# A change to a kernel

A Trainium2 kernel in raw Bass. Each change is traced through the code before it is run; then its result is given, and at the end why.

## The inputs

From the reference program:

~~~python
kernel_name = 'mk_gnn_preln_d2_gnn_r64_35de19'
~~~

The reference program's inputs, by name, type and shape:

~~~text
x: float32 [50000, 128]
src: int32 [25000]
dst: int32 [25000]
edge_attr_128: float32 [25000, 128]
L0_gnn_W_l: float32 [128, 128]
L0_gnn_W_r: float32 [128, 128]
L1_gnn_W1: float32 [256, 128]
L1_gnn_b1: float32 [128]
L1_gnn_g1: float32 [128]
L1_gnn_be1: float32 [128]
L1_gnn_W2: float32 [128, 128]
L1_gnn_b2: float32 [128]
L1_gnn_g2: float32 [128]
L1_gnn_be2: float32 [128]
L1_gnn_W3: float32 [128, 128]
L1_gnn_b3: float32 [128]
~~~

## The kernel

This version passes the check below. Parts that the changes do not touch are left out, as marked.

~~~python
from contextlib import ExitStack
import concourse.bass as bass
from concourse import mybir
P = 128
ROWS = 4
GROUP = P * ROWS
CHUNKS = 2 * ROWS
ROUND = 2 * GROUP
def this(sem, par, i, inc=1):
    return sem[par], (i + 1) * inc
def two_ago(sem, par, i, inc=1):
    return sem[par], i * inc
def last(sem, par, i, inc=1):
    return sem[1 - par], (i + par) * inc
def gnn_layers(nc, x, src, dst, edge_attr, WlT, WrT, W1, b1, g1, be1, W2, b2, g2, be2, W3, b3, out):
    fp32 = mybir.dt.float32
    fp16 = mybir.dt.float16
    i32 = mybir.dt.int32
    u32 = mybir.dt.uint32
    ALU = mybir.AluOpType
    ACT = mybir.ActivationFunctionType
    N, D = x.shape
    E = src.shape[0]
    EPS = 1e-5
    ACT_A = 4
    RF = N // ROUND
    IT = RF // 2
    NODE_TAIL = [P, (N - RF * ROUND - GROUP) // ROWS]
    EDGE_TAIL = (E - RF * GROUP) // ROWS
    assert RF % 2 == 0 and E // GROUP == RF and GROUP + NODE_TAIL[1] * ROWS == N - RF * ROUND
    assert EDGE_TAIL * ROWS == E - RF * GROUP and 0 < EDGE_TAIL <= P and 0 < NODE_TAIL[1] <= P
    KEPT = 16
    KEPT_LATER = 21
    assert 3 <= KEPT < KEPT_LATER <= IT - 3
    ACC_ROWS = 3 * P * -(-(N + GROUP) // (3 * P))
    ZPARTS = 12
    ZREP = 4
    ZCOLS = ACC_ROWS * D // P // IT // ZREP
    assert ZCOLS * IT * ZREP * P == ACC_ROWS * D and IT == 2 * ZPARTS
    COLS = (RF + 1) * CHUNKS
    def node_rows(t):
        full = t[0:RF * ROUND, :].rearrange("(r n p j) d -> r p n (j d)", n=2, p=P, j=ROWS)
        a = t[RF * ROUND:RF * ROUND + GROUP, :].rearrange("(p j) d -> p (j d)", j=ROWS)
        b = t[RF * ROUND + GROUP:N, :].rearrange("(p j) d -> p (j d)", j=ROWS)
        return full, (a, b)
    def edge_cols(t):
        return (t[0:RF * GROUP].rearrange("(r p j) -> r p j", p=P, j=ROWS),
                t[RF * GROUP:E].rearrange("(p j) -> p j", j=ROWS))
    acc1 = nc.dram_tensor("acc1", (ACC_ROWS, D), fp32).ap()
    acc2 = nc.dram_tensor("acc2", (ACC_ROWS, D), fp32).ap()
    y_dram = nc.dram_tensor("y_dram", (N, D), fp32).ap()
    x1_dram = nc.dram_tensor("x1_dram", (N, D), fp32).ap()
    z_dram = nc.dram_tensor("z_dram", (RF - 2 * KEPT + 1, P, ROUND), fp32).ap()
    zz_dram = nc.dram_tensor("zz_dram", (RF - 2 * KEPT_LATER + 1, P, ROUND), fp32).ap()
    zy_dram = nc.dram_tensor("zy_dram", (RF - 2 * KEPT_LATER + 1, P, ROUND), fp32).ap()
    x_v, y_v, x1_v, out_v = (node_rows(t) for t in (x, y_dram, x1_dram, out))
# ... lines 57 to 60 left out
    ea_v = (edge_attr[0:RF * GROUP, :].rearrange("(r p j) d -> r p (j d)", p=P, j=ROWS),
            edge_attr[RF * GROUP:E, :].rearrange("(p j) d -> p (j d)", j=ROWS))
    acc1_z = acc1.rearrange("(p r) d -> p (r d)", p=P).rearrange("p (k a c) -> k p a c", k=ZPARTS, c=ZCOLS)
    acc2_z = acc2.rearrange("(p r) d -> p (r d)", p=P).rearrange("p (k a c) -> k p a c", k=IT, c=ZCOLS)
    def column(t):
        return t.rearrange("(p a) -> p a", a=1)
    ctx = ExitStack()
    with ctx:
        def sb(name, shape, dt=fp32):
            return ctx.enter_context(nc.sbuf_tensor(name, shape, dt))
        def sem(name):
            return ctx.enter_context(nc.semaphore(name))
        def pair(name):
            return [sem(f"{name}_{k}") for k in range(2)]
        wl = sb("wl", [P, D]); wr = sb("wr", [P, D]); w1a = sb("w1a", [P, D]); w1b = sb("w1b", [P, D])
# ... lines 76 to 82 left out
        zeros = sb("zeros", [P, ZCOLS])
        dump = sb("dump", [P, ROWS])
        dst_tab = sb("dst_tab", [P, RF + 1, 4, ROWS])
        src_tab = sb("src_tab", [P, RF + 1, 2, ROWS])
        rdeg = sb("rdeg", [P, COLS])
        xin = sb("xin", [P, 2, CHUNKS, D])
# ... lines 89 to 105 left out
        aux = part([P, 2, CHUNKS, D])
        table_ints = aux[:, :, :, :].rearrange("p a c d -> p (a c d)").bitcast(i32)
        IC = (RF + 1) * ROWS
        raw = table_ints[:, 0:2 * IC].rearrange("p (k c) -> p k c", k=2)
        ints = table_ints[:, 2 * IC:4 * IC].rearrange("p (k c) -> p k c", k=2)
        res = sb("res", [P, 2, CHUNKS, D])
        hT = sb("hT", [P, 2, CHUNKS, P])
        rows = part([P, 2, ROWS, D])
        hE = part([P, 2, ROWS, D])
# ... lines 115 to 123 left out
        cols = part([P, 2, 4, ROWS])
# ... lines 125 to 135 left out
        ps = ctx.enter_context(nc.psum_tensor("ps", [P, 8, 512], fp32))
        psR = ps[:, 0:2, :].rearrange("p b (j c) -> p (b j) c", c=P)
        psQ = ps[:, 2:4, :].rearrange("p b (j c) -> p (b j) c", c=P)
# ... lines 139 to 150 left out
        s_zero2 = sem("acc2_zeroed")
        s_turn = sem("pool_turn")
        s_eps = sem("eps_set")
        def phase(tag, names):
            return {k: pair(f"{tag}_{k}") for k in names.split()}
        common = ("row_loaded rows_loaded mv_ready sd_ready normed act_normed nm_ready targets transposed "
                  "relu product summed sum_copied v_ready v_copied added stored")
        A = phase("a", common + " x_loaded icol_loaded h_ready")
        H = phase("h", "ready used")
        B = phase("b", common + " y_loaded a_loaded z_copied z_stored")
        C = phase("c", "loaded z_loaded transposed added silu stats stored")
        F = phase("f", "z_loaded product silu stats stored")
        G = phase("g", "x_loaded z_loaded scaled product done stored")
        s_sc1 = pair("acc1_scattered")
# ... lines 165 to 171 left out
        def pieces(tail):
            return [(slice(0, ROWS), NODE_TAIL[0]), (slice(ROWS, CHUNKS), NODE_TAIL[1])] if tail else \
                [(slice(0, CHUNKS), P)]
        def chunk_parts(tail):
            return [(c, NODE_TAIL[c // ROWS] if tail else P) for c in range(CHUNKS)]
        def edge_parts(tail):
            return EDGE_TAIL if tail else P
        def flat(t, par, c, p):
            return t[0:p, par, c, :].rearrange("p c d -> p (c d)")
        def rounds(eng, body, lo=0, hi=IT):
            if hi > lo:
                for par in range(2):
                    body(lo, par, False)
            if hi > lo + 1:
                with eng.Fori(lo + 1, hi) as i:
                    for par in range(2):
                        body(i, par, False)
        def sweep(eng, body, kept_its):
            def fixed(r):
                return (r // 2, r % 2, r == RF, r // 2 >= kept_its) if 0 <= r <= RF else None
            def peeled(lo, hi):
                for r in range(lo, hi):
                    body(fixed(r - 1), fixed(r), fixed(r + 1))
            def loop(lo, hi, spill):
                with eng.Fori(lo, hi) as i:
                    body((i - 1, 1, False, spill), (i, 0, False, spill), (i, 1, False, spill))
                    body((i, 0, False, spill), (i, 1, False, spill), (i + 1, 0, False, spill))
            peeled(0, 4)
            loop(2, kept_its - 1, False)
            if kept_its + 3 < IT:
                peeled(2 * kept_its - 2, 2 * kept_its + 4)
                loop(kept_its + 2, IT - 1, True)
                peeled(2 * IT - 2, RF + 1)
            else:
                peeled(2 * kept_its - 2, RF + 1)
        def kept(i, par):
            return zT[:, 2 * i + par, :].rearrange("p (c q) -> p c q", q=P)
        def spill_store(eng, d, r, par, tail, sems):
            if tail:
                for c, p in ((slice(0, ROWS), NODE_TAIL[0]), (slice(ROWS, CHUNKS), NODE_TAIL[1])):
                    eng.dma_start(d[r].rearrange("f (c q) -> f c q", q=P)[:, c, 0:p], zs[:, par, c, 0:p])\
                        .then_inc(sems[par], 16)
            else:
                eng.dma_start(d[r], zs[:, par, :, :].rearrange("p c q -> p (c q)")).then_inc(sems[par], 16)
        @block.sync
        def _(sp):
# ... lines 218 to 223 left out
            for k, v in enumerate((dst_v, src_v)):
                sp.dma_start(raw[:, k, 0:RF * ROWS].rearrange("p (r j) -> p r j", j=ROWS),
                             v[0].rearrange("r p j -> p r j")).then_inc(s_idx, 16)
                sp.dma_start(raw[0:EDGE_TAIL, k, RF * ROWS:], v[1]).then_inc(s_idx, 16)
            def load_nodes(t, v, r, tail, sem):
                for n in range(2 if tail else 0):
                    p = NODE_TAIL[n]
                    sp.dma_start(t[0:p, n * ROWS:(n + 1) * ROWS, :].rearrange("p j d -> p (j d)"),
                                 v[1][n]).then_inc(sem, 16)
                if not tail:
                    sp.dma_start(t.rearrange("p (n j) d -> p n (j d)", n=2), v[0][r]).then_inc(sem, 16)
            def store_nodes(t, v, r, tail, sem):
                for n in range(2 if tail else 0):
                    p = NODE_TAIL[n]
                    sp.dma_start(v[1][n], t[0:p, n * ROWS:(n + 1) * ROWS, :].rearrange("p j d -> p (j d)"))\
                        .then_inc(sem, 16)
                if not tail:
                    sp.dma_start(v[0][r], t.rearrange("p (n j) d -> p n (j d)", n=2)).then_inc(sem, 16)
            def load_a(i, par, tail, spill):
                r = 2 * i + par
                sp.wait_ge(*two_ago(A["rows_loaded"], par, i, 64))
                dst_i, src_i = (dst[RF * GROUP:E], src_v[1]) if tail else (dst_row[r], src_v[0][r])
                p = EDGE_TAIL if tail else P
                sp.dma_start(icol[0:p, par, :], src_i.bitcast(u32)).then_inc(A["icol_loaded"][par], 16)
                sp.wait_ge(*two_ago(A["targets"], par, i))
                sp.dma_start(irow[:, par, 0:p * ROWS], dst_i.partition_broadcast(P))\
                    .then_inc(A["row_loaded"][par], 16)
                if spill:
                    sp.wait_ge(*two_ago(A["added"], par, i))
                    load_nodes(xin[:, par, :, :], x_v, r, tail, A["x_loaded"][par])
                else:
                    sp.wait_ge(*two_ago(A["mv_ready"], par, i))
                    load_nodes(kept(i, par), x_v, r, False, A["x_loaded"][par])
            def store_a(i, par, tail, spill):
                if par == 0 and not tail:
                    sp.dma_start(acc2_z[i], zeros[:, :].unsqueeze(1).broadcast_to([P, ZREP, ZCOLS]))\
                        .then_inc(s_zero2, 16)
                if spill:
                    sp.wait_ge(*this(A["added"], par, i))
                    store_nodes(res[:, par, :, :], y_v, 2 * i + par, tail, A["stored"][par])
            def stream(load, store, kept_its, first=lambda: None):
                load(0, 0, False, False)
                load(0, 1, False, False)
                first()
                with sp.Fori(0, kept_its - 1) as i:
                    for par in range(2):
                        store(i, par, False, False)
                        load(i + 1, par, False, False)
                for par in range(2):
                    store(kept_its - 1, par, False, False)
                    load(kept_its, par, False, True)
                with sp.Fori(kept_its, IT - 1) as i:
                    for par in range(2):
                        store(i, par, False, True)
                        load(i + 1, par, False, True)
                store(IT - 1, 0, False, True)
                load(IT, 0, True, True)
                store(IT - 1, 1, False, True)
                store(IT, 0, True, True)
            def all_stored(sems, kept_its):
                sp.wait_ge(sems[0], 16 * (IT - kept_its + 2))
                sp.wait_ge(sems[1], 16 * (IT - kept_its))
            def clear_acc1():
                sp.wait_ge(s_zeros, 1)
                for k in range(ZPARTS):
                    sp.dma_start(acc1_z[k], zeros[:, :].unsqueeze(1).broadcast_to([P, 2 * ZREP, ZCOLS]))\
                        .then_inc(s_zero1, 16)
            stream(load_a, store_a, KEPT, clear_acc1)
            def load_b(i, par, tail, spill):
                r = 2 * i + par
                src_i, ea = (src[RF * GROUP:E], ea_v[1]) if tail else (src_row[r], ea_v[0][r])
                p = EDGE_TAIL if tail else P
                sp.wait_ge(*two_ago(B["added"], par, i))
                load_nodes(aux[:, par, :, :], acc1_v, r, tail, B["a_loaded"][par])
                sp.wait_ge(*two_ago(B["targets"], par, i))
                sp.dma_start(irow[:, par, 0:p * ROWS], src_i.partition_broadcast(P))\
                    .then_inc(B["row_loaded"][par], 16)
                sp.wait_ge(*two_ago(B["summed"], par, i))
                sp.dma_start(rows[0:p, par, :, :].rearrange("p j d -> p (j d)"), ea)\
                    .then_inc(B["rows_loaded"][par], 16)
                if spill:
                    sp.wait_ge(*two_ago(B["transposed"], par, i))
                    load_nodes(xin[:, par, :, :], y_v, r, tail, B["y_loaded"][par])
            def store_b(i, par, tail, spill):
                sp.wait_ge(*this(B["added"], par, i))
                store_nodes(res[:, par, :, :], x1_v, 2 * i + par, tail, B["stored"][par])
            def spill_load(d, r, par, tail, sems):
                if tail:
                    for c, p in ((slice(0, ROWS), NODE_TAIL[0]), (slice(ROWS, CHUNKS), NODE_TAIL[1])):
                        sp.dma_start(zs[:, par, c, 0:p], d[r].rearrange("f (c q) -> f c q", q=P)[:, c, 0:p])\
                            .then_inc(sems[par], 16)
                else:
                    sp.dma_start(zs[:, par, :, :].rearrange("p c q -> p (c q)"), d[r]).then_inc(sems[par], 16)
            all_stored(A["stored"], KEPT)
            sp.wait_ge(*this(s_sc1, 0, IT, 64))
            sp.wait_ge(*this(s_sc1, 1, IT - 1, 64))
            sp.wait_ge(*this(A["transposed"], 0, IT))
            sp.wait_ge(*this(A["targets"], 0, IT))
            stream(load_b, store_b, KEPT)
            def load_c(i, par, tail, spill):
                r = 2 * i + par
                sp.wait_ge(*two_ago(C["transposed"], par, i))
                load_nodes(xin[:, par, :, :], acc2_v, r, tail, C["loaded"][par])
                if spill:
                    sp.wait_ge(C["stored"][par], (i - KEPT_LATER) * 16)
                    spill_load(z_dram, r - 2 * KEPT, par, tail, C["z_loaded"])
            def fetch_kept():
                for r in range(2 * KEPT, 2 * KEPT_LATER):
                    sp.dma_start(zT[:, r, :], z_dram[r - 2 * KEPT]).then_inc(s_fetched, 16)
# ... lines 333 to 337 left out
            def store_c(i, par, tail, spill):
                if spill:
                    sp.wait_ge(*this(C["silu"], par, i))
                    sp.wait_ge(*this(C["stats"], par, i))
                    spill_store(sp, zz_dram, 2 * (i - KEPT_LATER) + par, par, tail, C["stored"])
            stream(load_c, store_c, KEPT_LATER, fetch_kept)
            def load_f(i, par, tail, spill):
                if spill:
                    sp.wait_ge(F["stored"][par], (i - KEPT_LATER) * 16)
                    spill_load(zz_dram, 2 * (i - KEPT_LATER) + par, par, tail, F["z_loaded"])
            def store_f(i, par, tail, spill):
                if spill:
                    sp.wait_ge(*this(F["silu"], par, i))
                    sp.wait_ge(*this(F["stats"], par, i))
                    spill_store(sp, zy_dram, 2 * (i - KEPT_LATER) + par, par, tail, F["stored"])
            all_stored(C["stored"], KEPT_LATER)
            stream(load_f, store_f, KEPT_LATER)
            def load_g(i, par, tail, spill):
                sp.wait_ge(*two_ago(G["done"], par, i))
                load_nodes(xin[:, par, :, :], x1_v, 2 * i + par, tail, G["x_loaded"][par])
                if spill:
                    sp.wait_ge(*two_ago(G["product"], par, i))
                    spill_load(zy_dram, 2 * (i - KEPT_LATER) + par, par, tail, G["z_loaded"])
            def store_g(i, par, tail, spill):
                sp.wait_ge(*this(G["done"], par, i))
                store_nodes(res[:, par, :, :], out_v, 2 * i + par, tail, G["stored"][par])
# ... lines 364 to 368 left out
        def _(pool):
# ... lines 370 to 383 left out
            def hold(s, value):
                pool.wait_ge(s, value)
                pool.sem_inc(s_turn, 1)
            def gather(i, par, tail):
                p = edge_parts(tail)
                hold(*this(A["icol_loaded"], par, i, 16))
                hold(*two_ago(A["h_ready"], par, i))
                for j in range(ROWS):
                    pool.indirect_dma_start(
                        rows[0:p, par, j, :], None, x,
                        bass.IndirectOffsetOnAxis(ap=icol[0:p, par, j:j + 1], axis=0))\
                        .then_inc(A["rows_loaded"][par], 16)
            def scatter(ph, acc, s_sc, i, par, tail):
                p = edge_parts(tail)
                hold(*this(ph["v_copied"], par, i))
                hold(*this(ph["targets"], par, i))
                hold(*last(s_sc, par, i, 64))
                for j in range(ROWS):
                    pool.indirect_dma_start(
                        acc, bass.IndirectOffsetOnAxis(ap=target[0:p, par, j:j + 1], axis=0),
                        vrow[0:p, par, j, :], None, compute_op=ALU.add).then_inc(s_sc[par], 16)
            gather(0, 0, False)
            gather(0, 1, False)
            pool.wait_ge(s_zero1, 16 * ZPARTS)
            for par in range(2):
                gather(1, par, False)
# ... lines 410 to 415 left out
            scatter(A, acc1, s_sc1, IT - 1, 0, False)
            scatter(A, acc1, s_sc1, IT - 1, 1, False)
            scatter(A, acc1, s_sc1, IT, 0, True)
            pool.wait_ge(s_zero2, 16 * IT)
            rounds(pool, lambda i, par, tail: scatter(B, acc2, s_sc2, i, par, tail))
            scatter(B, acc2, s_sc2, IT, 0, True)
        @block.scalar
        def _(act):
            act.wait_ge(s_eps, 1)
            nc.scalar.activation(warm[:, :], eps[:, :], ACT.Sqrt)
            def root(ph, after):
                if after:
                    i, par = after[:2]
                    act.wait_ge(*this(ph["mv_ready"], par, i))
                    nc.scalar.activation(sd[:, par, :], mv[:, par, :, 1], ACT.Sqrt, bias=eps[:, :])\
                        .then_inc(ph["sd_ready"][par], 1)
            def normalise(ph, t, to, i, par, tail, chunks):
                act.wait_ge(*two_ago(ph["transposed"], par, i))
                for c, p in chunk_parts(tail)[:chunks]:
                    k = ROWS + c
                    ins = nc.scalar.activation(to[0:p, par, c, :], t[0:p, c, :], ACT.Identity,
                                               bias=nm[0:p, par, k:k + 1], scale=rs[0:p, par, k:k + 1])
                ins.then_inc(ph["act_normed"][par], 1)
            def relu(ph, i, par, tail):
                act.wait_ge(*this(ph["transposed"], par, i))
                act.wait_ge(*two_ago(ph["product"], par, i))
                for c, p in pieces(tail):
                    ins = nc.scalar.activation(hT[:, par, c, 0:p], psR[:, c, 0:p], ACT.Relu)
                ins.then_inc(ph["relu"][par], 1)
            def copy_sums(ph, i, par, tail):
                p = edge_parts(tail)
                act.wait_ge(*this(ph["summed"], par, i))
                act.wait_ge(*last(ph["v_ready"], par, i))
                nc.scalar.activation(sumT[:, :, 0:p], psA[:, :, 0:p], ACT.Copy)\
                    .then_inc(ph["sum_copied"][par], 1)
            def copy_v(ph, s_sc, i, par, tail):
                p = edge_parts(tail)
                act.wait_ge(*this(ph["v_ready"], par, i))
                act.wait_ge(*two_ago(s_sc, par, i, 64))
                nc.scalar.activation(vrow[0:p, par, :, :], psV[0:p, :, :], ACT.Copy).then_inc(ph["v_copied"][par], 1)
            def body_a(before, now, after):
                i, par, tail, spill = now
                p = edge_parts(tail)
                act.wait_ge(*this(A["nm_ready"], par, i))
                act.wait_ge(*two_ago(A["summed"], par, i))
                for j in range(ROWS):
                    ins = nc.scalar.activation(hE[0:p, par, j, :], rows[0:p, par, j, :], ACT.Relu,
                                               bias=nm[0:p, par, j:j + 1], scale=rs[0:p, par, j:j + 1])
                ins.then_inc(A["h_ready"][par], 1)
                normalise(A, xin[:, par, :, :] if spill else kept(i, par), aux, i, par, tail, ACT_A)
                relu(A, i, par, tail)
                root(A, after)
                copy_sums(A, i, par, tail)
                copy_v(A, s_sc1, i, par, tail)
            root(A, (0, 0))
            sweep(act, body_a, KEPT)
            def copy_z(i, par, tail, spill):
                act.wait_ge(*this(B["product"], par, i))
                for c, p in pieces(tail):
                    ins = nc.scalar.activation(z_of(i, par, c, p, spill), psQ[:, c, 0:p], ACT.Copy)
                ins.then_inc(B["z_copied"][par], 1)
                if spill:
                    act.wait_ge(*this(B["z_copied"], par, i))
                    spill_store(act, z_dram, 2 * (i - KEPT) + par, par, tail, B["z_stored"])
            def body_b(before, now, after):
                i, par, tail, spill = now
                act.wait_ge(*this(B["nm_ready"], par, i))
                normalise(B, res[:, par, :, :], xin, i, par, tail, CHUNKS)
                root(B, after)
                if before:
                    copy_z(*before)
                copy_sums(B, i, par, tail)
                if spill:
                    act.wait_ge(B["z_stored"][par], (i - KEPT) * 16)
                relu(B, i, par, tail)
                copy_v(B, s_sc2, i, par, tail)
            def z_of(i, par, c, p, spill):
                return zs[:, par, c, 0:p] if spill else kept(i, par)[:, c, 0:p]
# ... lines 494 to 497 left out
            def silu_c(spill):
                def body(i, par, tail):
                    act.wait_ge(*this(C["added"], par, i))
                    for c, p in pieces(tail):
                        t = z_of(i, par, c, p, spill)
                        ins = nc.scalar.activation(t, t, ACT.Silu, bias=vecs[:, 0:1])
                    ins.then_inc(C["silu"][par], 1)
                return body
# ... lines 506 to 509 left out
            def bn_root(k):
                act.wait_ge(s_bn[k], 1)
                nc.scalar.activation(bn[:, k, 2:3], bn[:, k, 1:2], ACT.Sqrt, bias=eps[:, :]).then_inc(s_bn[k], 1)
# ... lines 513 to 515 left out
            def silu_f(spill):
                def body(i, par, tail):
                    act.wait_ge(*this(F["product"], par, i))
                    for c, p in pieces(tail):
                        ins = nc.scalar.activation(z_of(i, par, c, p, spill), ps2[par][:, c, 0:p], ACT.Silu,
                                                   bias=bn[:, 0, 7:8])
                    ins.then_inc(F["silu"][par], 1)
                return body
# ... lines 524 to 530 left out
            def scale_g(spill):
                def body(i, par, tail):
                    if spill:
                        act.wait_ge(G["z_loaded"][par], (i - KEPT_LATER + 1) * 16 + (16 if tail else 0))
                    else:
                        act.wait_ge(*two_ago(G["product"], par, i))
                    for c, p in pieces(tail):
                        ins = nc.scalar.activation(hT[:, par, c, 0:p], z_of(i, par, c, p, spill), ACT.Identity,
                                                   bias=bn[:, 1, 6:7], scale=bn[:, 1, 4:5])
                    ins.then_inc(G["scaled"][par], 1)
                return body
# ... lines 542 to 545 left out
        def _(dve):
            done = [0]
            def link(ins):
                done[0] += 1
                ins.then_inc(s_chain, 1)
                dve.wait_ge(s_chain, done[0])
# ... lines 552 to 574 left out
            def link_(ins):
                chain["n"] += 1
                ins.then_inc(s_chain, 1)
                dve.wait_ge(s_chain, chain["at"] + chain["n"])
            def compare(ph, i, par, tail):
                p = edge_parts(tail)
                dve.wait_ge(*this(ph["mv_ready"], par, i))
                dve.wait_ge(*this(ph["row_loaded"], par, i, 16))
                dve.wait_ge(*two_ago(ph["summed"], par, i))
                row = irow[0:p, par, 0:p * ROWS].rearrange("p (q j) -> p j q", j=ROWS)
                for j in range(ROWS):
                    at = j * (j + 1) // 2
                    ins = nc.vector.scalar_tensor_tensor(
                        same[0:p, par, at:at + j + 1, 0:p], row[:, 0:j + 1, :], cols[0:p, par, 0, j:j + 1],
                        order[0:p, ROWS - 1 - j:ROWS, 0:p], ALU.is_equal, ALU.mult,
                        accum_out=count[0:p, par, j:j + 1])
                link_(ins)
                dve.wait_ge(*two_ago(s_sc1 if ph is A else s_sc2, par, i, 64))
                link_(nc.vector.scalar_tensor_tensor(shift[0:p, par, :], count[0:p, par, :], 1.5,
                                                     cols[0:p, par, 1, :], ALU.is_gt, ALU.mult))
                nc.vector.tensor_tensor(target[0:p, par, :], shift[0:p, par, :], cols[0:p, par, 0, :], ALU.add)\
                    .then_inc(ph["targets"][par], 1)
            def chained(body, per):
                def run(before, now, after):
                    chain["at"] = done[0] + (2 * now[0] + now[1]) * per
                    chain["n"] = 0
                    body(before, now, after)
                    assert chain["n"] == per, chain["n"]
                return run
            def histogram(i, par, tail):
                p = edge_parts(tail)
                dve.wait_ge(*two_ago(H["used"], par, i))
                chain["at"], chain["n"] = done[0] + 2 * i + par, 0
                link_(nc.vector.tensor_copy(cols[:, par, :, :], dst_tab[:, 2 * i + par, :, :]))
                for j in range(ROWS):
                    nc.vector.tensor_scalar(hotp[0:p, par, j, :], iota_p[0:p, :], cols[0:p, par, 2, j:j + 1], None,
                                            ALU.is_equal)
                    ins = nc.vector.tensor_scalar(hotc[0:p, par, j, :], iota_c[0:p, :], cols[0:p, par, 3, j:j + 1],
                                                  None, ALU.is_equal)
                ins.then_inc(H["ready"][par], 1)
# ... lines 615 to 620 left out
            def scales(ph, i, par):
                dve.wait_ge(*this(ph["sd_ready"], par, i))
                link_(nc.vector.reciprocal(rs[:, par, :], sd[:, par, :]))
                link_(nc.vector.scalar_tensor_tensor(nm[:, par, :], mv[:, par, :, 0], -1.0, rs[:, par, :],
                                                     ALU.mult, ALU.mult))
                dve.sem_inc(ph["nm_ready"][par], 1)
            def add_a(i, par, tail, spill):
                dve.wait_ge(*this(A["product"], par, i))
                if spill:
                    dve.wait_ge(A["stored"][par], (i - KEPT) * 16)
                for c, q in pieces(tail):
                    if spill:
                        ins = nc.vector.tensor_tensor(res[0:q, par, c, :], psQ[0:q, c, :], xin[0:q, par, c, :], ALU.add)
                    else:
                        y = kept(i, par)[:, c, :]
                        ins = nc.vector.tensor_tensor(y, psQ[:, c, :], y, ALU.add)
                ins.then_inc(A["added"][par], 1)
            def body_a(before, now, after):
                i, par, tail, spill = now
                p = edge_parts(tail)
                dve.wait_ge(*((A["x_loaded"][0], 16 * (IT + 2)) if tail else this(A["x_loaded"], par, i, 16)))
                x_t = xin[:, par, :, :] if spill else kept(i, par)
                for c, q in chunk_parts(tail):
                    nc.vector.bn_stats(st6[0:q, par, ROWS + c, :], x_t[0:q, c, :])
                dve.wait_ge(*this(A["rows_loaded"], par, i, 64))
                for j in range(ROWS):
                    ins = nc.vector.bn_stats(st6[0:p, par, j, :], rows[0:p, par, j, :])
                link_(ins)
                nc.vector.tensor_copy(cols[:, par, :, :], dst_tab[:, 2 * i + par, :, :])
                for c, q in chunk_parts(tail):
                    nc.vector.bn_aggr(mv[0:q, par, ROWS + c, :], st6[0:q, par, ROWS + c, :])
                for j in range(ROWS):
                    ins = nc.vector.bn_aggr(mv[0:p, par, j, :], st6[0:p, par, j, :])
                ins.then_inc(A["mv_ready"][par], 1)
                compare(A, i, par, tail)
                if before:
                    add_a(*before)
                dve.wait_ge(*two_ago(A["h_ready"], par, i))
                dve.wait_ge(*two_ago(A["act_normed"], par, i))
                scales(A, i, par)
                dve.wait_ge(*two_ago(A["transposed"], par, i))
                for c, q in chunk_parts(tail)[ACT_A:]:
                    k = ROWS + c
                    ins = nc.vector.tensor_scalar(aux[0:q, par, c, :], x_t[0:q, c, :], mv[0:q, par, k, 0:1],
                                                  rs[0:q, par, k:k + 1], ALU.subtract, ALU.mult)
                ins.then_inc(A["normed"][par], 1)
            sweep(dve, chained(body_a, 5), KEPT)
            add_a(IT, 0, True, True)
            done[0] += (RF + 1) * 5
            def body_b(before, now, after):
                i, par, tail, spill = now
                r = 2 * i + par
                if spill:
                    dve.wait_ge(B["y_loaded"][par], (i - KEPT + 1) * 16 + (16 if tail else 0))
                dve.wait_ge(*((B["a_loaded"][0], 16 * (IT + 2)) if tail else this(B["a_loaded"], par, i, 16)))
                dve.wait_ge(*two_ago(B["stored"], par, i, 16))
                dve.wait_ge(*two_ago(B["act_normed"], par, i))
                for c, q in pieces(tail):
                    n = c.stop - c.start
                    deg = rdeg[0:q, bass.ds(r * CHUNKS + c.start, n)].unsqueeze(2).broadcast_to([q, n, D])
                    ins = nc.vector.tensor_tensor(res[0:q, par, c, :], aux[0:q, par, c, :], deg, ALU.mult)
                link_(ins)
                for c, q in pieces(tail):
                    y = xin[0:q, par, c, :] if spill else kept(i, par)[0:q, c, :]
                    ins = nc.vector.tensor_tensor(res[0:q, par, c, :], res[0:q, par, c, :], y, ALU.add)
                ins.then_inc(B["added"][par], 1)
                dve.wait_ge(*this(B["added"], par, i))
                for c, q in chunk_parts(tail):
                    ins = nc.vector.bn_stats(st6[0:q, par, ROWS + c, :], res[0:q, par, c, :])
                link_(ins)
                nc.vector.tensor_copy(cols[:, par, 0:2, :], src_tab[:, r, :, :])
                for c, q in chunk_parts(tail):
                    ins = nc.vector.bn_aggr(mv[0:q, par, ROWS + c, :], st6[0:q, par, ROWS + c, :])
                ins.then_inc(B["mv_ready"][par], 1)
                compare(B, i, par, tail)
                scales(B, i, par)
            sweep(dve, chained(body_b, 6), KEPT)
            done[0] += (RF + 1) * 6
            def z_of(i, par, c, p, spill):
                return zs[:, par, c, 0:p] if spill else kept(i, par)[:, c, 0:p]
            def count_batch(ph, i, par, tail, spill):
                dve.wait_ge(*this(ph["silu"], par, i))
                for n in range(2):
                    p = NODE_TAIL[n] if tail else P
                    c = slice(n * ROWS, (n + 1) * ROWS)
                    ins = nc.vector.bn_stats(bst[:, bass.ds((2 * i + par) * 2 + n, 1), :].rearrange("p a s -> p (a s)"),
                                             z_of(i, par, c, p, spill))
                ins.then_inc(ph["stats"][par], 1)
            def body_c(before, now, after):
                i, par, tail, spill = now
                dve.wait_ge(*this(C["transposed"], par, i))
                if spill:
                    dve.wait_ge(C["z_loaded"][par], (i - KEPT_LATER + 1) * 16 + (16 if tail else 0))
                for c, p in pieces(tail):
                    t = z_of(i, par, c, p, spill)
                    ins = nc.vector.tensor_tensor(t, ps2[par][:, c, 0:p], t, ALU.add)
                ins.then_inc(C["added"][par], 1)
                if before:
                    count_batch(C, *before)
# ... lines 720 to 741 left out
            def body_f(before, now, after):
                count_batch(F, *now)
# ... lines 744 to 761 left out
        def _(pe):
# ... lines 763 to 766 left out
            def count_edges(i, par, tail):
                p = edge_parts(tail)
                pe.wait_ge(*this(H["ready"], par, i))
                for j in range(ROWS):
                    ins = nc.tensor.matmul(psH, hotp[0:p, par, j, :], hotc[0:p, par, j, :], start=False,
                                           stop=bool(tail and j == ROWS - 1))
                ins.then_inc(H["used"][par], 1)
            rounds(pe, count_edges)
            count_edges(IT, 0, True)
            def transposes(t, ps_t, par, tail):
                for c, p in chunk_parts(tail):
                    ins = nc.tensor.transpose(ps_t[:, c, 0:p], t[0:p, par, c, :], ident[0:p, 0:p])
                return ins
            def presum(t, par, tail):
                p = edge_parts(tail)
                for j in reversed(range(ROWS)):
                    at = j * (j + 1) // 2
                    ins = nc.tensor.matmul(psA[:, 0:j + 1, 0:p], t[0:p, par, j, :], same[0:p, par, at:at + j + 1, 0:p],
                                           start=(j == ROWS - 1), stop=(j == 0))
                return ins
            def edge_product(w, par, tail):
                p = edge_parts(tail)
                for j in range(ROWS):
                    ins = nc.tensor.matmul(psV[0:p, j, :], sumT[:, j, 0:p], w[:, :], start=True, stop=True)
                return ins
            def round_a(i, par, tail):
                pe.wait_ge(*this(A["normed"], par, i))
                pe.wait_ge(*this(A["act_normed"], par, i))
                pe.wait_ge(*last(A["relu"], par, i))
                transposes(aux, psR, par, tail).then_inc(A["transposed"][par], 1)
                pe.wait_ge(*this(A["h_ready"], par, i))
                pe.wait_ge(*this(A["targets"], par, i))
                pe.wait_ge(*last(A["sum_copied"], par, i))
                presum(hE, par, tail).then_inc(A["summed"][par], 1)
                pe.wait_ge(*this(A["relu"], par, i))
                pe.wait_ge(*last(A["added"], par, i))
                for c, q in chunk_parts(tail):
                    ins = nc.tensor.matmul(psQ[0:q, c, :], hT[:, par, c, 0:q], wr[:, :], start=True, stop=True)
                ins.then_inc(A["product"][par], 1)
                pe.wait_ge(*this(A["sum_copied"], par, i))
                pe.wait_ge(*last(A["v_copied"], par, i))
                edge_product(wl, par, tail).then_inc(A["v_ready"][par], 1)
            rounds(pe, round_a)
            round_a(IT, 0, True)
            def round_b(i, par, tail):
                pe.wait_ge(*this(B["rows_loaded"], par, i, 16))
                pe.wait_ge(*this(B["targets"], par, i))
                pe.wait_ge(*last(B["sum_copied"], par, i))
                presum(rows, par, tail).then_inc(B["summed"][par], 1)
                pe.wait_ge(*this(B["act_normed"], par, i))
                pe.wait_ge(*last(B["relu"], par, i))
                transposes(xin, psR, par, tail).then_inc(B["transposed"][par], 1)
                pe.wait_ge(*this(B["sum_copied"], par, i))
                pe.wait_ge(*last(B["v_copied"], par, i))
                edge_product(w1b, par, tail).then_inc(B["v_ready"][par], 1)
                pe.wait_ge(*this(B["relu"], par, i))
                pe.wait_ge(*last(B["z_copied"], par, i))
                for n in range(2):
                    q = NODE_TAIL[n] if tail else P
                    c = slice(n * ROWS, (n + 1) * ROWS)
                    ins = nc.tensor.matmul(psQ[:, c, 0:q], w1a[:, :], hT[:, par, c, 0:q], start=True, stop=True)
                ins.then_inc(B["product"][par], 1)
            rounds(pe, round_b)
            round_b(IT, 0, True)
            def round_c(i, par, tail):
                pe.wait_ge(*((C["loaded"][0], 16 * (IT + 2)) if tail else this(C["loaded"], par, i, 16)))
                pe.wait_ge(*two_ago(C["added"], par, i))
                transposes(xin, ps2[par], par, tail).then_inc(C["transposed"][par], 1)
            pe.wait_ge(*this(B["relu"], 0, IT))
            pe.wait_ge(*this(B["z_copied"], 0, IT))
# ... lines 837 to 841 left out
                def body(i, par, tail):
                    pe.wait_ge(*two_ago(F["silu"], par, i))
                    if spill:
                        pe.wait_ge(F["z_loaded"][par], (i - KEPT_LATER + 1) * 16 + (16 if tail else 0))
                    for n in range(2):
                        q = NODE_TAIL[n] if tail else P
                        c = slice(n * ROWS, (n + 1) * ROWS)
                        t = zs[:, par, c, 0:q] if spill else \
                            zT[:, 2 * i + par, :].rearrange("p (c q) -> p c q", q=P)[:, c, 0:q]
                        ins = nc.tensor.matmul(ps2[par][:, c, 0:q], w2s[:, :], t, start=True, stop=True)
                    ins.then_inc(F["product"][par], 1)
# ... lines 853 to 856 left out
            def round_g(i, par, tail):
                pe.wait_ge(*this(G["scaled"], par, i))
                pe.wait_ge(*two_ago(G["done"], par, i))
                for c, q in chunk_parts(tail):
                    ins = nc.tensor.matmul(ps2[par][0:q, c, :], hT[:, par, c, 0:q], w3[:, :], start=True, stop=True)
                ins.then_inc(G["product"][par], 1)
# ... lines 863 to 866 left out
_ARGS = ["x", "src", "dst", "edge_attr_128", "L0_gnn_W_l", "L0_gnn_W_r", "L1_gnn_W1", "L1_gnn_b1", "L1_gnn_g1",
         "L1_gnn_be1", "L1_gnn_W2", "L1_gnn_b2", "L1_gnn_g2", "L1_gnn_be2", "L1_gnn_W3", "L1_gnn_b3"]
def kernel(**inputs):
# ... lines 870 to 875 left out
    for name in _ARGS:
# ... lines 877 to 881 left out
        args.append(nc.dram_tensor(f"in_{name}_dram", a.shape, _mybir.dt.from_np(a.dtype), kind="ExternalInput").ap())
    shape = tuple(inputs["x"].shape)
    args.append(nc.dram_tensor("out_0_dram", shape, _mybir.dt.float32, kind="ExternalOutput").ap())
# ... lines 885 to 888 left out
~~~

## The check

Each version is built for the chip and then run in the instruction-level simulator with its race detector on. The run must end, and the outputs must be finite and agree with the reference within bounds. A version can fail by a data race, a semaphore race, a deadlock, NaN or inf, wrong values, a read of memory that it has not written, or a refusal by the build. The simulator fills memory that was never written with NaN and refuses most reads of bytes that still belong to an earlier tile.

## Change 1, to the kernel above

~~~diff
--- before.py
+++ after.py
@@ -31,12 +31,13 @@
     assert EDGE_TAIL * ROWS == E - RF * GROUP and 0 < EDGE_TAIL <= P and 0 < NODE_TAIL[1] <= P
     KEPT = 16
     KEPT_LATER = 21
-    assert 3 <= KEPT < KEPT_LATER <= IT - 3
+    SPILLED = IT - KEPT
+    assert 3 <= SPILLED <= KEPT < KEPT_LATER <= IT - 3
     ACC_ROWS = 3 * P * -(-(N + GROUP) // (3 * P))
     ZPARTS = 12
-    ZREP = 4
-    ZCOLS = ACC_ROWS * D // P // IT // ZREP
-    assert ZCOLS * IT * ZREP * P == ACC_ROWS * D and IT == 2 * ZPARTS
+    ZREP = 2
+    ZCOLS = ACC_ROWS * D // P // RF // ZREP
+    assert ZCOLS * RF * ZREP * P == ACC_ROWS * D and RF == 4 * ZPARTS
     COLS = (RF + 1) * CHUNKS
     def node_rows(t):
         full = t[0:RF * ROUND, :].rearrange("(r n p j) d -> r p n (j d)", n=2, p=P, j=ROWS)
@@ -61,7 +62,7 @@
     ea_v = (edge_attr[0:RF * GROUP, :].rearrange("(r p j) d -> r p (j d)", p=P, j=ROWS),
             edge_attr[RF * GROUP:E, :].rearrange("(p j) d -> p (j d)", j=ROWS))
     acc1_z = acc1.rearrange("(p r) d -> p (r d)", p=P).rearrange("p (k a c) -> k p a c", k=ZPARTS, c=ZCOLS)
-    acc2_z = acc2.rearrange("(p r) d -> p (r d)", p=P).rearrange("p (k a c) -> k p a c", k=IT, c=ZCOLS)
+    acc2_z = acc2.rearrange("(p r) d -> p (r d)", p=P).rearrange("p (k a c) -> k p a c", k=RF, c=ZCOLS)
     def column(t):
         return t.rearrange("(p a) -> p a", a=1)
     ctx = ExitStack()
@@ -186,16 +187,19 @@
                 with eng.Fori(lo + 1, hi) as i:
                     for par in range(2):
                         body(i, par, False)
-        def sweep(eng, body, kept_its):
+        def sweep(eng, body, kept_its, wide=False):
             def fixed(r):
                 return (r // 2, r % 2, r == RF, r // 2 >= kept_its) if 0 <= r <= RF else None
+            n = 4 if wide else 3
             def peeled(lo, hi):
                 for r in range(lo, hi):
-                    body(fixed(r - 1), fixed(r), fixed(r + 1))
+                    body(*(fixed(r + k) for k in range(-1, n - 1)))
             def loop(lo, hi, spill):
                 with eng.Fori(lo, hi) as i:
-                    body((i - 1, 1, False, spill), (i, 0, False, spill), (i, 1, False, spill))
-                    body((i, 0, False, spill), (i, 1, False, spill), (i + 1, 0, False, spill))
+                    near = [(i - 1, 1, False, spill), (i, 0, False, spill), (i, 1, False, spill),
+                            (i + 1, 0, False, spill), (i + 1, 1, False, spill)]
+                    body(*near[0:n])
+                    body(*near[1:n + 1])
             peeled(0, 4)
             loop(2, kept_its - 1, False)
             if kept_its + 3 < IT:
@@ -206,6 +210,13 @@
                 peeled(2 * kept_its - 2, RF + 1)
         def kept(i, par):
             return zT[:, 2 * i + par, :].rearrange("p (c q) -> p c q", q=P)
+        def place_a(i, par, late):
+            return (2 * (i - SPILLED) + par, kept(i - SPILLED, par)) if late else \
+                (2 * (i + KEPT) + par, kept(i + KEPT - SPILLED, par))
+        def round_a_of(i, par, tail, late):
+            return RF if tail else place_a(i, par, late)[0]
+        def rows_a(i, par, tail, late):
+            return xin[:, par, :, :] if tail else place_a(i, par, late)[1]
         def spill_store(eng, d, r, par, tail, sems):
             if tail:
                 for c, p in ((slice(0, ROWS), NODE_TAIL[0]), (slice(ROWS, CHUNKS), NODE_TAIL[1])):
@@ -239,8 +250,8 @@
                         .then_inc(sem, 16)
                 if not tail:
                     sp.dma_start(v[0][r], t.rearrange("p (n j) d -> p n (j d)", n=2)).then_inc(sem, 16)
-            def load_a(i, par, tail, spill):
-                r = 2 * i + par
+            def load_a(i, par, tail, late):
+                r = round_a_of(i, par, tail, late)
                 sp.wait_ge(*two_ago(A["rows_loaded"], par, i, 64))
                 dst_i, src_i = (dst[RF * GROUP:E], src_v[1]) if tail else (dst_row[r], src_v[0][r])
                 p = EDGE_TAIL if tail else P
@@ -248,19 +259,23 @@
                 sp.wait_ge(*two_ago(A["targets"], par, i))
                 sp.dma_start(irow[:, par, 0:p * ROWS], dst_i.partition_broadcast(P))\
                     .then_inc(A["row_loaded"][par], 16)
-                if spill:
-                    sp.wait_ge(*two_ago(A["added"], par, i))
-                    load_nodes(xin[:, par, :, :], x_v, r, tail, A["x_loaded"][par])
+                sp.wait_ge(*two_ago(A["mv_ready"], par, i))
+                load_nodes(rows_a(i, par, tail, late), x_v, r, tail, A["x_loaded"][par])
+            def store_a(i, par, tail, late):
+                if not tail:
+                    sp.dma_start(acc2_z[2 * i + par], zeros[:, :].unsqueeze(1).broadcast_to([P, ZREP, ZCOLS]))\
+                        .then_inc(s_zero2, 16)
+                if tail or not late:
+                    sp.wait_ge(*this(A["added"], par, i))
+                    store_nodes(res[:, par, :, :] if tail else rows_a(i, par, tail, late), y_v,
+                                round_a_of(i, par, tail, late), tail, A["stored"][par])
                 else:
-                    sp.wait_ge(*two_ago(A["mv_ready"], par, i))
-                    load_nodes(kept(i, par), x_v, r, False, A["x_loaded"][par])
-            def store_a(i, par, tail, spill):
-                if par == 0 and not tail:
-                    sp.dma_start(acc2_z[i], zeros[:, :].unsqueeze(1).broadcast_to([P, ZREP, ZCOLS]))\
-                        .then_inc(s_zero2, 16)
-                if spill:
-                    sp.wait_ge(*this(A["added"], par, i))
-                    store_nodes(res[:, par, :, :], y_v, 2 * i + par, tail, A["stored"][par])
+                    sp.wait_ge(A["stored"][par], 16 * SPILLED)
+            def step_a(before, now, after, ahead):
+                if ahead:
+                    load_a(*ahead)
+                if before:
+                    store_a(*before)
             def stream(load, store, kept_its, first=lambda: None):
                 load(0, 0, False, False)
                 load(0, 1, False, False)
@@ -286,9 +301,13 @@
             def clear_acc1():
                 sp.wait_ge(s_zeros, 1)
                 for k in range(ZPARTS):
-                    sp.dma_start(acc1_z[k], zeros[:, :].unsqueeze(1).broadcast_to([P, 2 * ZREP, ZCOLS]))\
+                    sp.dma_start(acc1_z[k], zeros[:, :].unsqueeze(1).broadcast_to([P, 4 * ZREP, ZCOLS]))\
                         .then_inc(s_zero1, 16)
-            stream(load_a, store_a, KEPT, clear_acc1)
+            load_a(0, 0, False, False)
+            load_a(0, 1, False, False)
+            clear_acc1()
+            sweep(sp, step_a, SPILLED, wide=True)
+            store_a(IT, 0, True, True)
             def load_b(i, par, tail, spill):
                 r = 2 * i + par
                 src_i, ea = (src[RF * GROUP:E], ea_v[1]) if tail else (src_row[r], ea_v[0][r])
@@ -416,7 +435,7 @@
             scatter(A, acc1, s_sc1, IT - 1, 0, False)
             scatter(A, acc1, s_sc1, IT - 1, 1, False)
             scatter(A, acc1, s_sc1, IT, 0, True)
-            pool.wait_ge(s_zero2, 16 * IT)
+            pool.wait_ge(s_zero2, 16 * RF)
             rounds(pool, lambda i, par, tail: scatter(B, acc2, s_sc2, i, par, tail))
             scatter(B, acc2, s_sc2, IT, 0, True)
         @block.scalar
@@ -454,7 +473,7 @@
                 act.wait_ge(*two_ago(s_sc, par, i, 64))
                 nc.scalar.activation(vrow[0:p, par, :, :], psV[0:p, :, :], ACT.Copy).then_inc(ph["v_copied"][par], 1)
             def body_a(before, now, after):
-                i, par, tail, spill = now
+                i, par, tail, late = now
                 p = edge_parts(tail)
                 act.wait_ge(*this(A["nm_ready"], par, i))
                 act.wait_ge(*two_ago(A["summed"], par, i))
@@ -462,13 +481,13 @@
                     ins = nc.scalar.activation(hE[0:p, par, j, :], rows[0:p, par, j, :], ACT.Relu,
                                                bias=nm[0:p, par, j:j + 1], scale=rs[0:p, par, j:j + 1])
                 ins.then_inc(A["h_ready"][par], 1)
-                normalise(A, xin[:, par, :, :] if spill else kept(i, par), aux, i, par, tail, ACT_A)
+                normalise(A, rows_a(i, par, tail, late), aux, i, par, tail, ACT_A)
+                copy_sums(A, i, par, tail)
                 relu(A, i, par, tail)
+                copy_v(A, s_sc1, i, par, tail)
                 root(A, after)
-                copy_sums(A, i, par, tail)
-                copy_v(A, s_sc1, i, par, tail)
             root(A, (0, 0))
-            sweep(act, body_a, KEPT)
+            sweep(act, body_a, SPILLED)
             def copy_z(i, par, tail, spill):
                 act.wait_ge(*this(B["product"], par, i))
                 for c, p in pieces(tail):
@@ -624,37 +643,31 @@
                 link_(nc.vector.scalar_tensor_tensor(nm[:, par, :], mv[:, par, :, 0], -1.0, rs[:, par, :],
                                                      ALU.mult, ALU.mult))
                 dve.sem_inc(ph["nm_ready"][par], 1)
-            def add_a(i, par, tail, spill):
+            def add_a(i, par, tail, late):
                 dve.wait_ge(*this(A["product"], par, i))
-                if spill:
-                    dve.wait_ge(A["stored"][par], (i - KEPT) * 16)
+                x_t = rows_a(i, par, tail, late)
+                y_t = res[:, par, :, :] if tail else x_t
                 for c, q in pieces(tail):
-                    if spill:
-                        ins = nc.vector.tensor_tensor(res[0:q, par, c, :], psQ[0:q, c, :], xin[0:q, par, c, :], ALU.add)
-                    else:
-                        y = kept(i, par)[:, c, :]
-                        ins = nc.vector.tensor_tensor(y, psQ[:, c, :], y, ALU.add)
+                    ins = nc.vector.tensor_tensor(y_t[0:q, c, :], psQ[0:q, c, :], x_t[0:q, c, :], ALU.add)
                 ins.then_inc(A["added"][par], 1)
             def body_a(before, now, after):
-                i, par, tail, spill = now
+                i, par, tail, late = now
                 p = edge_parts(tail)
                 dve.wait_ge(*((A["x_loaded"][0], 16 * (IT + 2)) if tail else this(A["x_loaded"], par, i, 16)))
-                x_t = xin[:, par, :, :] if spill else kept(i, par)
+                x_t = rows_a(i, par, tail, late)
                 for c, q in chunk_parts(tail):
                     nc.vector.bn_stats(st6[0:q, par, ROWS + c, :], x_t[0:q, c, :])
                 dve.wait_ge(*this(A["rows_loaded"], par, i, 64))
                 for j in range(ROWS):
                     ins = nc.vector.bn_stats(st6[0:p, par, j, :], rows[0:p, par, j, :])
                 link_(ins)
-                nc.vector.tensor_copy(cols[:, par, :, :], dst_tab[:, 2 * i + par, :, :])
+                nc.vector.tensor_copy(cols[:, par, :, :], dst_tab[:, round_a_of(i, par, tail, late), :, :])
                 for c, q in chunk_parts(tail):
                     nc.vector.bn_aggr(mv[0:q, par, ROWS + c, :], st6[0:q, par, ROWS + c, :])
                 for j in range(ROWS):
                     ins = nc.vector.bn_aggr(mv[0:p, par, j, :], st6[0:p, par, j, :])
                 ins.then_inc(A["mv_ready"][par], 1)
                 compare(A, i, par, tail)
-                if before:
-                    add_a(*before)
                 dve.wait_ge(*two_ago(A["h_ready"], par, i))
                 dve.wait_ge(*two_ago(A["act_normed"], par, i))
                 scales(A, i, par)
@@ -664,7 +677,9 @@
                     ins = nc.vector.tensor_scalar(aux[0:q, par, c, :], x_t[0:q, c, :], mv[0:q, par, k, 0:1],
                                                   rs[0:q, par, k:k + 1], ALU.subtract, ALU.mult)
                 ins.then_inc(A["normed"][par], 1)
-            sweep(dve, chained(body_a, 5), KEPT)
+                if before:
+                    add_a(*before)
+            sweep(dve, chained(body_a, 5), SPILLED)
             add_a(IT, 0, True, True)
             done[0] += (RF + 1) * 5
             def body_b(before, now, after):
@@ -790,22 +805,22 @@
                     ins = nc.tensor.matmul(psV[0:p, j, :], sumT[:, j, 0:p], w[:, :], start=True, stop=True)
                 return ins
             def round_a(i, par, tail):
+                pe.wait_ge(*this(A["h_ready"], par, i))
+                pe.wait_ge(*this(A["targets"], par, i))
+                pe.wait_ge(*last(A["sum_copied"], par, i))
+                presum(hE, par, tail).then_inc(A["summed"][par], 1)
                 pe.wait_ge(*this(A["normed"], par, i))
                 pe.wait_ge(*this(A["act_normed"], par, i))
                 pe.wait_ge(*last(A["relu"], par, i))
                 transposes(aux, psR, par, tail).then_inc(A["transposed"][par], 1)
-                pe.wait_ge(*this(A["h_ready"], par, i))
-                pe.wait_ge(*this(A["targets"], par, i))
-                pe.wait_ge(*last(A["sum_copied"], par, i))
-                presum(hE, par, tail).then_inc(A["summed"][par], 1)
+                pe.wait_ge(*this(A["sum_copied"], par, i))
+                pe.wait_ge(*last(A["v_copied"], par, i))
+                edge_product(wl, par, tail).then_inc(A["v_ready"][par], 1)
                 pe.wait_ge(*this(A["relu"], par, i))
                 pe.wait_ge(*last(A["added"], par, i))
                 for c, q in chunk_parts(tail):
                     ins = nc.tensor.matmul(psQ[0:q, c, :], hT[:, par, c, 0:q], wr[:, :], start=True, stop=True)
                 ins.then_inc(A["product"][par], 1)
-                pe.wait_ge(*this(A["sum_copied"], par, i))
-                pe.wait_ge(*last(A["v_copied"], par, i))
-                edge_product(wl, par, tail).then_inc(A["v_ready"][par], 1)
             rounds(pe, round_a)
             round_a(IT, 0, True)
             def round_b(i, par, tail):
~~~

### Trace

1. The diff, in order.
- Constants: SPILLED = 8. From `RF == 4 * ZPARTS`, RF = 48 and IT = 24. ZREP goes 4 to 2, and ZCOLS is divided by RF.
- `acc2_z` now has k = RF slices.
- `sweep` gains `wide`, which adds a fourth descriptor.
- `place_a`, `round_a_of`, `rows_a`: new round order and new zT slots.
- SP: `load_a`, `store_a`, `step_a`, and `sweep(sp, step_a, SPILLED, wide=True)` replaces `stream`.
- `clear_acc1` repeats 4 * ZREP. Pool waits `s_zero2` at 16 * RF.
- ACT `body_a`: `copy_sums` moves before `relu`; `root` goes last.
- DVE: `add_a` works in place except on the tail, and moves to the end of `body_a`; its wait on `stored` is gone.
- PE `round_a`: presum, transposes, edge product, node product.

2. Zeroing sizes. With X = ACC_ROWS*D/P, old ZCOLS = X/24/4 = X/96, new = X/48/2 = X/96. acc1's a-dimension is 96/12 = 8 = 4*ZREP. acc2's is 96/48 = 2 = ZREP. `store_a` issues one zero DMA for each of rounds 0..47, so s_zero2 ends at 768 = 16 * RF. `clear_acc1` waits for `s_zeros` before any of them. Sizes and counts agree.

3. Does `sweep` with 8 visit every round once with the right `late`? peeled 0..3; loop(2,7) covers rounds 4..13; peeled 14..19; loop(10,23) covers 20..45; peeled 46..48. In the first loop at i = 6 the furthest descriptor is (7,1), still early. In the second at i = 10 the earliest is (9,1), late; at i = 22 the furthest is (23,1), round 47. The tail appears only as `fixed(48)`, loaded at r = 46. Loads 0 and 1 are issued up front, then r+2 each step; stores run r-1, and `store_a(IT, 0, True, True)` adds the last. Every index falls once.

4. Which bytes hold what? Early i = 0..7 takes rounds 32..47 into kept its 8..15. Late i = 8..23 takes rounds 0..31 into kept its 0..15. Phase B reads kept(i) for i < 16 as rounds 0..31, and y_dram for 32..47 and the tail. Both match. `dst_tab`, `src_v` and `dst_row` use the same `round_a_of`; semaphores and chain counts keep the sequential i. The histogram still runs in its own order over every round. Names agree.

5. Slot reuse: late i = 16 loads x over kept(8), which held early i = 0's y. Can the store still be reading? At r = 17 `store_a` for (8,0) runs `sp.wait_ge(A["stored"][par], 16 * SPILLED)` = 128, and at r = 18 the same for parity 1. Exactly eight stores per parity were issued, so 128 means all landed, as the DMA page of the Trainium skill requires the full count. The load for (16,0) is issued at r = 30. The store itself waited on `added`, which follows product, relu, transposed and both norm semaphores, so ACT and DVE readers of the slot are ordered too. Closed.

6. In-place add: does it overwrite x while ACT's normalise or DVE's tensor_scalar still needs it? `add_a` waits for product(r); PE waited relu(r), ACT waited transposed(r), PE waited normed(r) and act_normed(r). Ordered.

7. The removed wait on `stored` guarded res. In phase A only the tail now writes res, once. B's first write of res waits for `a_loaded`, issued after `all_stored(A["stored"], KEPT)`: parity 0 gets 8*16 + 2*16 = 160 = 16*(24-16+2), parity 1 gets 128. xin is used only by the tail in A. B's ACT write of xin follows B nm_ready, set by DVE after the tail add. Both are guarded.

8. x_loaded: could two loads in flight fill one wait? load(r+2) waits `two_ago(A["mv_ready"])`, set after DVE waited x_loaded(r). One load per parity is in flight; the tail's two DMAs are awaited together at 16*26 = 416. The icol and irow waits are unchanged. No ambiguous count.

9. Deadlock around DVE's late add. DVE body(r) needs sd_ready(r), which ACT gives at the end of body(r-1), after copy_v(r-1). That needs v_ready(r-1): PE needs normed(r-1), set before DVE's add_a(r-2), and v_copied(r-2). PE's product(r-2), which add_a(r-2) awaits, needs added(r-3), from the end of body(r-2). `root` for r needs mv_ready(r), early in DVE body(r). No arrow returns to the end of body(r). First trip: body(0) has no add; body(1) adds 0, whose product waits on sem[1] at 0. Last: body(48) adds 47, product(48) proceeds, then add_a(IT). It drains.

10. PE against ACT. PE: summed(r), transposed(r), v_ready(r), product(r). ACT: h_ready, act_normed, sum_copied, relu, v_copied. sum_copied(r) needs summed(r) and v_ready(r-1); relu(r) needs transposed(r) and product(r-2). PE's edge product needs sum_copied(r), and its node product relu(r). The orders match.

11. SP and Pool. SP step r loads r+2, needing rows_loaded(r), targets(r), mv_ready(r), then waits added(r-1), from DVE body(r), whose inputs were issued at step r-2. Pool's middle loop is left out. Its printed head gathers rounds 0..3; gather(r+2) holds h_ready(r), while compare(r+2) needs scatter(r). The new SP wait before icol(r+4) is added(r), which needs DVE body(r+1) and only scatter(r-1). No cycle follows from the printed lines.

12. PSUM and shared buffers. psA is rewritten after sum_copied(r-1), psR after relu(r-1), psV after v_copied(r-1), psQ after added(r-1), all through `last`. hT, aux, sumT and vrow keep their waits. sd: root(r+1) follows nm_ready(r), hence DVE's read of sd(r-1). At A to B, PE's presum follows the A edge product, which waited for sum_copied; B's psV and psR writes follow ACT semaphores after A's copies; B's psQ product follows B relu, after the tail add. psH's placement is left out, but the first presum waits for DVE's `targets` and ACT's `h_ready`, after DVE entered body_a. The start flags keep their order within each bank; as the PSUM page of the Trainium skill says, clearing covers a bank, and no other group opens in psA midway.

13. Legality: the add keeps one PSUM input and one SBUF input, fp32. The y store from `kept` has the view form the x load used. The zT slots used in A stay at 0..31, as before.

14. Forecast: no fault found. The riskiest new access is the late x load into kept its 8..15 over y rows being stored; `sp.wait_ge(A["stored"][par], 16 * SPILLED)` closes it. What remains uncertain is Pool's unseen loop and the builder's handling of the extra index expressions. A pass is expected.

Verdict before the run: it passes the check (chance of passing: 88 in 100).

### Result

The version passed the check.

## Why change 1 passed

A near version deadlocked:

~~~text
DeadlockException: Deadlock detected!
simulate(): machine quiescent with 18 timeline(s) still parked — deadlock:
  core 0 I-1078: parked on SemWait { wait: SyncWait { sync_type: semaphore, id: 147, ant_name: Some("a_icol_loaded_1"), wait_mode: sem_ge_reg, wait_value: None, wait_reg: Some("Pool_tmp_1037") }, receive_overhead_ns: 8 }
  core 0 I-1535: parked on SemWait { wait: SyncWait { sync_type: semaphore, id: 114, ant_name: Some("a_mv_ready_0"), wait_mode: sem_ge_imm, wait_value: Some(9), wait_reg: None }, receive_overhead_ns: 8 }
[cut]
~~~

From that version to this one:

~~~diff
--- before.py
+++ after.py
@@ -213,5 +213,5 @@
         def place_a(i, par, late):
             return (2 * (i - SPILLED) + par, kept(i - SPILLED, par)) if late else \
-                (2 * (i + KEPT) + par, kept(i, par))
+                (2 * (i + KEPT) + par, kept(i + KEPT - SPILLED, par))
         def round_a_of(i, par, tail, late):
             return RF if tail else place_a(i, par, late)[0]
@@ -260,6 +260,4 @@
                 sp.dma_start(irow[:, par, 0:p * ROWS], dst_i.partition_broadcast(P))\
                     .then_inc(A["row_loaded"][par], 16)
-                if late and not tail:
-                    sp.wait_ge(A["stored"][par], 16 * SPILLED)
                 sp.wait_ge(*two_ago(A["mv_ready"], par, i))
                 load_nodes(rows_a(i, par, tail, late), x_v, r, tail, A["x_loaded"][par])
@@ -272,4 +270,6 @@
                     store_nodes(res[:, par, :, :] if tail else rows_a(i, par, tail, late), y_v,
                                 round_a_of(i, par, tail, late), tail, A["stored"][par])
+                else:
+                    sp.wait_ge(A["stored"][par], 16 * SPILLED)
             def step_a(before, now, after, ahead):
                 if ahead:
~~~

The easiest place to break was the reuse of zT slots. Early rounds leave y in a slot until its store lands, and a late x load later takes that slot.

The near version put early its 0..7 in `kept(i, par)`, so late i = 8 reused slot 0. It waited for `A["stored"][par]` at `16 * SPILLED` = 128 inside `load_a`. `step_a` loads `ahead` before it stores `before`, so load 16 runs at step 14. By then stores 0 to 12 are issued, seven of parity 0, at most 112. The eighth, round 14, is issued at step 15, behind that wait on the same queue.

The message fits. `a_mv_ready_0` at 9 is i = 8, parity 0, whose x never loads. Pool's `a_icol_loaded_1` is likely round 17, whose load SP never reached (register value not printed).

This version uses `kept(i + KEPT - SPILLED, par)`, its 8..15, first reused by late i = 16, loaded at step 30. The wait is now in `store_a`'s `else`, first reached at step 17, after all eight stores per parity are issued. It therefore can be met and still precedes the reuse. The deciding rule comes from the code: a wait must not stand on its queue ahead of the increments it needs.

The trace in hindsight. Step 5 decided it: the 128 wait runs at steps 17 and 18, the reuse at step 30, and eight stores per parity precede it. Recounts of steps 2, 3, 4, 7 and 8 agree (96/12 = 8, rounds 0..48, slots 0..31, 160 and 128, 416).

Step 11 is false for late rounds: "then waits added(r-1)" holds only where round r-1 is early or the tail; otherwise SP waits on `A["stored"]` at 128, which only stores already issued must meet, so its no-cycle result stands.

Step 11 rested partly on Pool's left-out loop and step 12 on psH's left-out placement. In the simulator the pass settles the doubts about that loop and the builder's handling of the index expressions; the chip was not run.

To carry over. When a load issued two rounds ahead waits for a total of stores on the same queue, count the stores already issued at that step. Then check that the wait still precedes the first reuse of the stored slots.
